# Per-group broadcast buffers for the routing scalars in the expert gating step

A Trainium2 kernel in raw Bass, reviewed for correctness before it was run.

## The reference

~~~python
import numpy as np
import jax
import jax.numpy as jnp
def _softmax(x, axis=-1):
    return jax.nn.softmax(x, axis=axis)
def _gelu(x):
    return jax.nn.gelu(x, approximate=True)
def _silu(x):
    return jax.nn.silu(x)
def _sigmoid(x):
    return jax.nn.sigmoid(x)
def _layernorm(x, axis=-1, eps=1e-05):
    m = jnp.mean(x, axis=axis, keepdims=True)
    v = jnp.var(x, axis=axis, keepdims=True)
    return (x - m) / jnp.sqrt(v + eps)
def _scatter_add(tgt, idx, src, axis=0):
    return tgt.at[idx].add(src)
def _segment_sum(src, seg, n):
    return jax.ops.segment_sum(src, seg, n)
kernel_name = 'mk_macaron_d1_jaxref_r4_e3b5d6'
def setup_inputs(seed: int=0):
    np.random.seed(seed)
    _w = jnp.asarray
    def _L0_attn_setup():
        import jax, jax.numpy as jnp
        import numpy as np
        DIM = 512
        H = 4
        KD = 512
        VD = 256
        DK = KD // H
        DV = VD // H
        LOW = 16
        NORMALIZER = 16.0
        EPS = 1e-05
        CHUNK = 64
        B, L = (2, 1024)
        def _chunk_gla(q, k, v, gk):
            b_, h_, l_, dk = q.shape
            dv = v.shape[-1]
            nc = l_ // CHUNK
            scale = dk ** (-0.5)
            def to_chunks(t):
                d = t.shape[-1]
                return t.reshape(b_, h_, nc, CHUNK, d).transpose(2, 0, 1, 3, 4)
            qc, kc, vc, gc = map(to_chunks, (q, k, v, gk))
            mask = jnp.tril(jnp.ones((CHUNK, CHUNK), bool))
            def step(S, inp):
                qi, ki, vi, gi = inp
                b = jnp.cumsum(gi, axis=-2)
                qe = qi * jnp.exp(b) * scale
                kd = ki * jnp.exp(-b)
                A = jnp.einsum('bhcd,bhsd->bhcs', qe, kd)
                A = jnp.where(mask, A, 0.0)
                o = jnp.einsum('bhcs,bhsv->bhcv', A, vi) + jnp.einsum('bhcd,bhdv->bhcv', qe, S)
                blast = b[..., -1:, :]
                S_new = jnp.exp(blast)[..., 0, :, None] * S + jnp.einsum('bhcd,bhcv->bhdv', ki * jnp.exp(blast - b), vi)
                return (S_new, o)
            S0 = jnp.zeros((b_, h_, dk, dv), q.dtype)
            _, outs = jax.lax.scan(step, S0, (qc, kc, vc, gc))
            return outs.transpose(1, 2, 0, 3, 4).reshape(b_, h_, l_, dv)
        key = jax.random.key(seed)
        ks = jax.random.split(key, 10)
        s = 0.02
        return {'x': jax.random.normal(ks[0], (B, L, DIM), jnp.float32), 'Wq': jax.random.normal(ks[1], (DIM, KD), jnp.float32) * s, 'Wk': jax.random.normal(ks[2], (DIM, KD), jnp.float32) * s, 'Wv': jax.random.normal(ks[3], (DIM, VD), jnp.float32) * s, 'Wgk1': jax.random.normal(ks[4], (DIM, LOW), jnp.float32) * s, 'Wgk2': jax.random.normal(ks[5], (LOW, KD), jnp.float32) * s, 'bgk2': jnp.zeros((KD,), jnp.float32), 'Wg': jax.random.normal(ks[6], (DIM, VD), jnp.float32) * s, 'Wnorm': jnp.ones((DV,), jnp.float32), 'Wo': jax.random.normal(ks[7], (VD, DIM), jnp.float32) * s}
    _L0_attn_in = _L0_attn_setup()
    def _L0_ffn_setup():
        import jax, jax.numpy as jnp
        import numpy as np
        TOP_K = 8
        NEG_INF = -1000000000.0
        key = jax.random.key(seed)
        ks = jax.random.split(key, 6)
        B, S, H, I, E, G, GS = (1, 512, 512, 352, 64, 8, 8)
        sc = 0.02
        return {'hidden_states': jax.random.normal(ks[0], (B, S, H), jnp.float32), 'gate_w': jax.random.normal(ks[1], (E, H), jnp.float32) * sc, 'mask_up_w': jax.random.normal(ks[2], (G, H, GS), jnp.float32) * sc, 'gate_proj_w': jax.random.normal(ks[3], (G, I, H), jnp.float32) * sc, 'up_proj_w': jax.random.normal(ks[4], (G, I, H), jnp.float32) * sc, 'down_proj_w': jax.random.normal(ks[5], (G, H, I), jnp.float32) * sc, 'inv_map': jnp.arange(G * GS, dtype=jnp.int64).reshape(G, GS)}
    _L0_ffn_in = _L0_ffn_setup()
    _d = {'L0_attn_x': _L0_attn_in['x'], 'L0_attn_Wq': _L0_attn_in['Wq'], 'L0_attn_Wk': _L0_attn_in['Wk'], 'L0_attn_Wv': _L0_attn_in['Wv'], 'L0_attn_Wgk1': _L0_attn_in['Wgk1'], 'L0_attn_Wgk2': _L0_attn_in['Wgk2'], 'L0_attn_bgk2': _L0_attn_in['bgk2'], 'L0_attn_Wg': _L0_attn_in['Wg'], 'L0_attn_Wnorm': _L0_attn_in['Wnorm'], 'L0_attn_Wo': _L0_attn_in['Wo'], 'L0_ffn_gate_w': _L0_ffn_in['gate_w'], 'L0_ffn_mask_up_w': _L0_ffn_in['mask_up_w'], 'L0_ffn_gate_proj_w': _L0_ffn_in['gate_proj_w'], 'L0_ffn_up_proj_w': _L0_ffn_in['up_proj_w'], 'L0_ffn_down_proj_w': _L0_ffn_in['down_proj_w'], 'L0_ffn_inv_map': _L0_ffn_in['inv_map']}
    _x0 = _d['L0_attn_x']
    _d['L0_attn_x'] = jax.random.normal(jax.random.fold_in(jax.random.key(seed), 1), (2, 1024, 512), dtype=_x0.dtype)
    del _x0
    return _d
def reference(L0_attn_x, L0_attn_Wq, L0_attn_Wk, L0_attn_Wv, L0_attn_Wgk1, L0_attn_Wgk2, L0_attn_bgk2, L0_attn_Wg, L0_attn_Wnorm, L0_attn_Wo, L0_ffn_gate_w, L0_ffn_mask_up_w, L0_ffn_gate_proj_w, L0_ffn_up_proj_w, L0_ffn_down_proj_w, L0_ffn_inv_map):
    def _L0_attn_ref(x, Wq, Wk, Wv, Wgk1, Wgk2, bgk2, Wg, Wnorm, Wo):
        import jax, jax.numpy as jnp
        import numpy as np
        DIM = 512
        H = 4
        KD = 512
        VD = 256
        DK = KD // H
        DV = VD // H
        LOW = 16
        NORMALIZER = 16.0
        EPS = 1e-05
        CHUNK = 64
        B, L = (2, 1024)
        def _chunk_gla(q, k, v, gk):
            b_, h_, l_, dk = q.shape
            dv = v.shape[-1]
            nc = l_ // CHUNK
            scale = dk ** (-0.5)
            def to_chunks(t):
                d = t.shape[-1]
                return t.reshape(b_, h_, nc, CHUNK, d).transpose(2, 0, 1, 3, 4)
            qc, kc, vc, gc = map(to_chunks, (q, k, v, gk))
            mask = jnp.tril(jnp.ones((CHUNK, CHUNK), bool))
            def step(S, inp):
                qi, ki, vi, gi = inp
                b = jnp.cumsum(gi, axis=-2)
                qe = qi * jnp.exp(b) * scale
                kd = ki * jnp.exp(-b)
                A = jnp.einsum('bhcd,bhsd->bhcs', qe, kd)
                A = jnp.where(mask, A, 0.0)
                o = jnp.einsum('bhcs,bhsv->bhcv', A, vi) + jnp.einsum('bhcd,bhdv->bhcv', qe, S)
                blast = b[..., -1:, :]
                S_new = jnp.exp(blast)[..., 0, :, None] * S + jnp.einsum('bhcd,bhcv->bhdv', ki * jnp.exp(blast - b), vi)
                return (S_new, o)
            S0 = jnp.zeros((b_, h_, dk, dv), q.dtype)
            _, outs = jax.lax.scan(step, S0, (qc, kc, vc, gc))
            return outs.transpose(1, 2, 0, 3, 4).reshape(b_, h_, l_, dv)
        b_, l_, _ = x.shape
        def heads(t, d):
            return t.reshape(b_, l_, H, d).transpose(0, 2, 1, 3)
        q = heads(x @ Wq, DK)
        k = heads(x @ Wk, DK)
        v = heads(x @ Wv, DV)
        gk = heads(x @ Wgk1 @ Wgk2 + bgk2, DK)
        gk = jax.nn.log_sigmoid(gk) / NORMALIZER
        o = _chunk_gla(q, k, v, gk)
        o = o.transpose(0, 2, 1, 3)
        g = (x @ Wg).reshape(b_, l_, H, DV)
        rms = o * jax.lax.rsqrt(jnp.mean(o * o, axis=-1, keepdims=True) + EPS) * Wnorm
        o = rms * (g * jax.nn.sigmoid(g))
        return o.reshape(b_, l_, VD) @ Wo
    def _L0_ffn_ref(hidden_states, gate_w, mask_up_w, gate_proj_w, up_proj_w, down_proj_w, inv_map):
        import jax, jax.numpy as jnp
        import numpy as np
        TOP_K = 8
        NEG_INF = -1000000000.0
        B, S, H = hidden_states.shape
        x = hidden_states.reshape(-1, H)
        N = x.shape[0]
        E = gate_w.shape[0]
        scores = jax.nn.softmax(x @ gate_w.T, axis=-1)
        topk_w, topk_idx = jax.lax.top_k(scores, TOP_K)
        w_e = jnp.zeros((N, E), x.dtype).at[jnp.arange(N)[:, None], topk_idx].add(topk_w)
        flat = w_e[:, inv_map]
        scalar = flat.sum(-1)
        soft = jax.nn.softmax(jnp.where(flat == 0, NEG_INF, flat), axis=-1)
        xg = x[:, None, :] + jnp.einsum('ngi,ghi->ngh', soft, mask_up_w)
        g = jnp.einsum('ngh,gih->ngi', xg, gate_proj_w)
        u = jnp.einsum('ngh,gih->ngi', xg, up_proj_w)
        a = jax.nn.silu(g) * u
        d = jnp.einsum('ngi,ghi->ngh', a, down_proj_w)
        y = jnp.einsum('ng,ngh->nh', scalar, d)
        return y.reshape(B, S, H)
    x = L0_attn_x
    x = x + 0.5 * _L0_ffn_ref(_layernorm(x, axis=-1), L0_ffn_gate_w, L0_ffn_mask_up_w, L0_ffn_gate_proj_w, L0_ffn_up_proj_w, L0_ffn_down_proj_w, L0_ffn_inv_map)
    x = x + _L0_attn_ref(_layernorm(x, axis=-1), L0_attn_Wq, L0_attn_Wk, L0_attn_Wv, L0_attn_Wgk1, L0_attn_Wgk2, L0_attn_bgk2, L0_attn_Wg, L0_attn_Wnorm, L0_attn_Wo)
    x = x + 0.5 * _L0_ffn_ref(_layernorm(x, axis=-1), L0_ffn_gate_w, L0_ffn_mask_up_w, L0_ffn_gate_proj_w, L0_ffn_up_proj_w, L0_ffn_down_proj_w, L0_ffn_inv_map)
    return x
_drawn_inputs = setup_inputs
def setup_inputs(seed=0):
    import zlib
    import numpy as np
    out = dict(_drawn_inputs(seed))
    spreads = {'L0_attn_bgk2': (0.0, 0.8), 'L0_attn_Wnorm': (1.0, 0.6)}
    factors = {'L0_attn_Wgk1': 8.0,
     'L0_attn_Wgk2': 8.0,
     'L0_ffn_gate_w': 8.0,
     'L0_ffn_mask_up_w': 8.0,
     'L0_ffn_gate_proj_w': 6.664,
     'L0_ffn_up_proj_w': 6.701,
     'L0_ffn_down_proj_w': 6.565}
    for name, (base, spread) in spreads.items():
        noise = np.random.default_rng([zlib.crc32(name.encode()), seed]).standard_normal(out[name].shape)
        drawn = base * np.exp(spread * noise) if base else spread * noise
        out[name] = jnp.asarray(drawn.astype(out[name].dtype))
    for name, factor in factors.items():
        out[name] = (out[name] * factor).astype(out[name].dtype)
    return out
~~~

## The kernel before

This version passed the check below.

Parts that the change does not touch are left out, as marked.

~~~python
from contextlib import ExitStack
import numpy as np
import concourse.bass as bass
from concourse import mybir
ALU = mybir.AluOpType
ACT = mybir.ActivationFunctionType
AX = mybir.AxisListType
F32 = mybir.dt.float32
F32R = mybir.dt.float32r
I32 = mybir.dt.int32
P = 128
TOK = 2048
D = 512
KC = D // P
NB = 512
BLOCKS = TOK // NB
NT = NB // P
E = 64
HE = E // 2
G = 8
GS = E // G
I = 352
HALF = G * I // 2 // P
CH = 2 * HALF
TOPK = 8
H = 4
DV = 64
LOW = 16
CK = 64
NCK = NB // CK
Q = 32
NQ = P // Q
EPS = 1e-5
SCALE = float(P) ** -0.5
NORM = 1.0 / 16.0
GW = 2 * P * KC
W_LO, W_M, WW = GW, 2 * GW, 2 * GW + 2 * P
SLABS = 7
S_VG, S_QK, S_WO = 0, 2, 6
PHASES = 8
BLK = (0, 1, 2, 0, 3, 1, 2, 3)
FINAL = (False, False, False, True, False, True, True, True)
ATT = {1: 0, 2: 1, 4: 2, 5: 3}
LN_R = (0, 1, 3, 5, 6, 8, 10, 11)
LN_T = (2, 4, 7, 9)
SLOTS = 3 * CH
def phase_a(b):
    return BLK.index(b)
def att_phase(t):
    return (1, 2, 4, 5)[t]
def build(nc, x, wgu, wdn, wat, w_gate, w_mup, w_gk1, w_gk2, bgk, wnorm, inv, c_id, c_mask, c_reset, c_iota, c_rank, out):
    with ExitStack() as ctx:
        def sb(name, shape, dt=F32):
            return ctx.enter_context(nc.sbuf_tensor(name, shape, dt))
        def sem(name):
            return ctx.enter_context(nc.semaphore(name))
        scr_w = nc.dram_tensor("scr_w", (CH, P, WW), F32, kind="Internal").ap()
        scr_d = nc.dram_tensor("scr_d", (CH, P, 2 * D), F32, kind="Internal").ap()
        scr_s = nc.dram_tensor("scr_s", (2, G, NB), F32, kind="Internal").ap()
        wt = sb("wt", [P, 2, WW], F32R)
        dt = sb("dt", [P, 2, 2 * D], F32R)
        tw = sb("tw", [P, 2, 2 * GW], F32R)
        x_res = sb("x_res", [P, 3, NT, D])
        x_hi = sb("x_hi", [P, 2, NQ, KC, NT, Q], F32R)
        x_lo = sb("x_lo", [P, 2, NQ, KC, NT, Q], F32R)
        softT = sb("softT", [P, 2, 2, NB], F32R)
        s_bc = sb("s_bc", [P, 4, NB])
        a_hi = sb("a_hi", [P, 2, NT, NQ, Q], F32R)
        a_lo = sb("a_lo", [P, 2, NT, NQ, Q], F32R)
        scal = sb("scal", [P, NT, G])
        scal_sq = sb("scal_sq", [P, NT * G])
        sig = sb("sig", [P, NB])
        act_t = sb("act_t", [P, NB])
        gate_s = sb("gate_s", [P, KC, 2 * E], F32R)
        k1_s = sb("k1_s", [P, KC, P], F32R)
        gk2_s = sb("gk2_s", [P, D], F32R)
        zs = sb("zs", [P, NB], F32R)
        og = sb("og", [P, 2, 2, 2, P], F32R)
        bias = sb("bias", [P, H])
        wn = sb("wn", [P, DV])
        ident = sb("ident", [P, P])
        fold_m = sb("fold_m", [P, 2 * E])
        reset = sb("reset", [P, NB])
        perm_i = sb("perm_i", [P, E], I32)
        perm_w = sb("perm_w", [P, E])
        rank = sb("rank", [P, 2, E])
        iota = sb("iota", [P, 1])
        cut = sb("cut", [P, NT])
        stats = sb("stats", [P, NT, 6])
        mv = sb("mv", [P, NT, 2])
        ve = sb("ve", [P, NT])
# ... lines 92 to 96 left out
        top = sb("top", [P, NT, TOPK])
        tb = sb("tb", [P, 6, NB])
        b_all = sb("b_all", [P, H, NB])
        q_all = sb("q_all", [P, H, NB])
        k_all = sb("k_all", [P, H, NB])
        k2t = sb("k2t", [P, NT, P])
        scm = sb("scm", [P, 2, NT, P])
# ... lines 104 to 129 left out
        route = tb_flat[:, 5 * NT * E:5 * NT * E + NT * 2 * P].rearrange("p (t c) -> p t c", t=NT)
        lgT = tb_flat[:, 5 * NT * E + NT * 2 * P:5 * NT * E + NT * 2 * P + NB].rearrange(
            "p (i b t) -> p i b t", i=NT, b=NQ)
        gated_sq = tb_flat[:, 0:2 * NB].rearrange("p (j v b t) -> p j v b t", j=NQ, v=2, b=NQ)
        soft_hi, soft_lo = (route[:, 2 * i:2 * i + 2, 0:P].rearrange("p h (i t) -> p h i t", i=NT) for i in range(2))
        e_pos, e_neg, e_rest = tb[:, 0:2, :], tb[:, 2:4, :], tb[:, 4:6, :]
# ... lines 136 to 138 left out
        bank = [ctx.enter_context(nc.psum_tensor(f"bank{i}", [P, NB], F32)) for i in range(8)]
        YB, GB, UB, W0, W1 = bank[0:4], bank[4], bank[5], bank[6], bank[7]
        def g_bank(n):
            return YB[2 * n - 2] if n in (1, 2) else GB
        def u_bank(n):
            return YB[2 * n - 1] if n in (1, 2) else UB
        def first_w(c):
            return (wt, tw)[c % 4 // 2][:, c % 2, 0:2 * GW]
        ld_id, ld_gate, ld_mup, ld_perm, ld_const, ld_mask = (
            sem(n) for n in ("ld_id", "ld_gate", "ld_mup", "ld_perm", "ld_const", "ld_mask"))
        ld_x = [sem(f"ld_x{i}") for i in range(5)]
        ld_x0 = [sem(f"ld_x0_{i}") for i in range(NT)]
        shift_ok = sem("shift_ok")
        gate_hi_ok, gate_ok, decay_hi, decay_ok = (sem(n) for n in ("gate_hi_ok", "gate_ok", "decay_hi", "decay_ok"))
        fold_ok = sem("fold_ok")
        raw_gu_in = [sem(f"raw_gu_in{i}") for i in range(2)]
        raw_d_in = [sem(f"raw_d_in{i}") for i in range(2)]
        raw_t_in = sem("raw_t_in")
        w_in = [sem(f"w_in{i}") for i in range(2)]
        d_in = [sem(f"d_in{i}") for i in range(2)]
        st_w = [sem(f"st_w{i}") for i in range(4)]
        st_m = [sem(f"st_m{i}") for i in range(2)]
        st_d = [sem(f"st_d{i}") for i in range(2)]
        st_out, st_last = [sem(f"st_out{i}") for i in range(NT)], sem("st_last")
        gu_hi_ok, gu_lo_ok, d_hi_ok, d_lo_ok, t_hi_ok, t_lo_ok = (
            sem(n) for n in ("gu_hi_ok", "gu_lo_ok", "d_hi_ok", "d_lo_ok", "t_hi_ok", "t_lo_ok"))
        m_mm, m_raw_ok, m_top_ok, m_ok = (sem(n) for n in ("m_mm", "m_raw_ok", "m_top_ok", "m_ok"))
        s_in, st_s = [sem(f"s_in{i}") for i in range(2)], sem("st_s")
        pool_init, setup_hi, setup_lo = (sem(n) for n in ("pool_init", "setup_hi", "setup_lo"))
        zero_ok = sem("zero_ok")
        g_ok, u_ok, d_used, sig_ok, t1_ok, t2_ok, a_hi_ok, a_lo_ok, x_ok = (
            sem(n) for n in ("g_ok", "u_ok", "d_used", "sig_ok", "t1_ok", "t2_ok", "a_hi_ok", "a_lo_ok", "x_ok"))
        stats_ok, mv_ok, ve_ok, rstd_ok, xn_ok, xT_ok, sq_ok, x_hi_ok, x_lo_ok = (
            sem(n) for n in ("stats_ok", "mv_ok", "ve_ok", "rstd_ok", "xn_ok", "xT_ok", "sq_ok", "x_hi_ok", "x_lo_ok"))
        sq_in = [sem(f"sq_in{i}") for i in range(2)]
        soft_in = [sem(f"soft_in{i}") for i in range(2)]
        logit_ok, logit_cp, folded, rmax_ok, exp_ok, gmax_ok, gexp_ok, route_ok, routeT_ok, route_cp = (
            sem(n) for n in ("logit_ok", "logit_cp", "folded", "rmax_ok", "exp_ok", "gmax_ok",
                             "gexp_ok", "route_ok", "routeT_ok", "route_cp"))
        scalT_ok = sem("scalT_ok")
        dve_step = sem("dve_step")
        vg_mm, vt_ok, gt_ok, gtw_ok, z1_ok, zs_hi_ok, zs_ok, z_mm, zmin_ok, zabs_ok, zexp_ok, zln_ok = (
            sem(n) for n in ("vg_mm", "vt_ok", "gt_ok", "gtw_ok", "z1_ok", "zs_hi_ok", "zs_ok", "z_mm", "zmin_ok",
                             "zabs_ok", "zexp_ok", "zln_ok"))
        scan_ok, rest_ok, e_ok, q_mm, k_mm, q_cp, k_cp, qe_ok, kd_ok, k2_ok = (
            sem(n) for n in ("scan_ok", "rest_ok", "e_ok", "q_mm", "k_mm", "q_cp", "k_cp", "qe_ok", "kd_ok", "k2_ok"))
        k2T_ok, k2_cp, sc_ok, sc_cp, sc_mask, upd_ok, state_ok, o_ok, o_cp, ms_ok, rr_ok, og_ok = (
            sem(n) for n in ("k2T_ok", "k2_cp", "sc_ok", "sc_cp", "sc_mask", "upd_ok", "state_ok", "o_ok", "o_cp", "ms_ok",
                             "rr_ok", "og_ok"))
        y_ok = sem("y_ok")
        og_sq, og_in = sem("og_sq"), [sem(f"og_in{i}") for i in range(2)]
        og_hi_ok, og_lo_ok, wo_ok, x2_ok = (sem(n) for n in ("og_hi_ok", "og_lo_ok", "wo_ok", "x2_ok"))
        x_t = x.rearrange("(b t p) d -> b p t d", p=P, t=NT)
        out_t = out.rearrange("(b t p) d -> b p t d", p=P, t=NT)
        N_CONST = 5
# ... lines 194 to 199 left out
            return x_res[:, b % 3, :, :]
        def turned(s):
            return x_lo[:, s, :, :, :, :].bitcast(F32)
        def by_quarter(a):
            return a.rearrange("p i b t -> p b i t")
        def in_order(a):
            return a.rearrange("p (b i t) -> p b i t", b=NQ, i=NT)
        def stat_slot(p):
            return 27 if p - 1 in ATT else 21
        def norm_slot(p):
            return 31 if p - 1 in ATT else 24
        def split_slot(p):
            return 36 if p - 1 in ATT else 33
        def routing_slot(p, k):
            return k if p == 0 or p - 1 not in ATT or k < 38 else (None if k == 38 else k - 1)
        def router_src(p):
            return q_all[:] if p == phase_a(3) else xr(BLK[p])
        def chunk(n):
            p, i = n // CH, n % CH
            return CH - 1 - i if p % 2 else i
        def group_rows(c):
            j, half = c // 2, c % 2
            ends = [r for r in range(32, P, 32) if (j * P + r) % I == 0]
            return [(half * (G // 2) + (j * P + r0) // I, r0, r1) for r0, r1 in zip([0] + ends, ends + [P])]
        def s_fill(n):
            return 16 * sum(len(group_rows(chunk(i))) for i in range(n % 2, n + 1, 2))
        def step_of(k):
            return {31: 5, 32: 1, 33: 2}.get(k, (k - 30) % 6)
        SPLIT = {4: S_VG, 9: S_VG + 1, 18: S_QK, 20: S_QK + 1, 24: S_QK + 2, 26: S_QK + 3, 28: S_WO}
        block = ctx.enter_context(nc.Block())
        @block.sync
        def _(sp):
            def raw_gate_up(c):
                j, half = c // 2, c % 2
                wait(sp, gu_lo_ok, c - 1)
                sp.dma_start(raw_gu[:, half, :], wgu[half, j]).then_inc(raw_gu_in[half], 16)
            def raw_down(c):
                j, half = c // 2, c % 2
                wait(sp, d_lo_ok, c - 1)
                sp.dma_start(raw_d[:, half, :], wdn[half, j]).then_inc(raw_d_in[half], 16)
            def load_w(p, i):
                n = p * CH + i
                c = chunk(n)
                half = c % 2
                if p == 1 and i < 6:
                    sp.wait_ge(st_w[c % 4], 16 * len(range(c % 4, CH, 4)))
                if p == 1 and i < 4:
                    sp.wait_ge(st_m[half], 16 * HALF)
                sp.wait_ge(u_ok, n - 1)
                sp.dma_start(wt[:, half, :].bitcast(F32), scr_w[c]).then_inc(w_in[half], 16)
            def load_d(p, i):
                n = p * CH + i
                c = chunk(n)
                half = c % 2
                if p == 1 and i < 4:
# ... lines 255 to 283 left out
            for c in range(2, CH):
# ... lines 285 to 291 left out
                if c in (4, 7):
                    b = (4, 7).index(c) + 1
                    sp.dma_start(xr(b), x_t[b]).then_inc(ld_x[b], 16)
            for p in range(1, PHASES):
                for c in range(CH):
                    if c == 4 and p in ATT:
# ... lines 298 to 300 left out
                    if c > 2:
                        load_d(p, c - 1)
                    if c == (12 if p in ATT else 10) and p + 1 < PHASES:
                        move_squares(LN_R[p + 1], (p + 1) % 2)
                    if c == 17 and p + 1 < PHASES:
                        move_soft(p + 1, 0)
                    if p == 3 and c == 2:
# ... lines 308 to 316 left out
            for i in range(NT):
                sp.wait_ge(x_ok, PHASES * NT - NT + i + 1)
                sp.dma_start(out_t[3][:, i, :], xr(3)[:, i, :]).then_inc(st_last, 16)
            for i in range(NT):
# ... lines 321 to 323 left out
        def _(pool):
# ... lines 325 to 342 left out
            def first_scales():
                for i, n in ((0, 1), (1, 1), (2, 2)):
# ... lines 345 to 350 left out
                    for j in range(i, i + n):
                        nc.gpsimd.tensor_scalar(shift[:, j:j + 1], mv[:, j, 0:1], rstd[:, j:j + 1], -1.0, ALU.mult, ALU.mult).then_inc(shift_ok, 1)
            def store_w(c):
                pool.wait_ge(gu_lo_ok, c + 1)
# ... lines 355 to 366 left out
            def first_slab(t):
                if t == 0:
                    pool.wait_ge(decay_ok, 1)
                else:
                    pool.wait_ge(o_ok, t * H)
                load_t(t, S_VG)
            def attention(t, q):
# ... lines 374 to 379 left out
                nc.gpsimd.tensor_tensor(
                    gt[:].rearrange("p t (h v) -> p (t h) v", h=H), gt[:].rearrange("p t (h v) -> p (t h) v", h=H),
                    wn[:].unsqueeze(1).broadcast_to([P, NT * H, DV]), ALU.mult).then_inc(gtw_ok, 1)
                for n in range(S_QK + 2, SLABS):
                    load_t(t, n)
# ... lines 385 to 406 left out
            for c in range(CH):
# ... lines 408 to 422 left out
                if c == 8:
                    nc.gpsimd.memset(scm[:], 0.0).then_inc(zero_ok, 1)
                    nc.gpsimd.memset(vtz[:], 0.0).then_inc(zero_ok, 1)
                    pool.wait_ge(zero_ok, 3)
            for q in range(1, PHASES):
                if q in ATT:
                    first_slab(ATT[q])
                if FINAL[q - 1]:
                    store_out(q - 1)
                if q in ATT:
                    attention(ATT[q], q)
                if q + 1 < PHASES:
                    rstd_of(LN_R[q + 1])
                if q in ATT:
                    attention_tail(ATT[q], q)
                elif q + 1 < PHASES:
                    move_soft(q + 1, 2)
        @block.scalar
        def _(act):
# ... lines 442 to 455 left out
            def t_hi(t, s):
# ... lines 457 to 462 left out
                elif t == 0:
                    act.wait_ge(u_ok, CH)
                    act.wait_ge(st_w[2 + s], 16 * len(range(2 + s, CH, 4)))
                else:
                    act.wait_ge(wo_ok, t * NT)
                copy(tw[:, n % 2, 0:GW], raw_t).then_inc(t_hi_ok, 1)
# ... lines 469 to 487 left out
            def router(p, k):
# ... lines 489 to 503 left out
                elif k == 46:
                    act.wait_ge(scalT_ok, p + 1)
                    act.dma_start(scr_s[p % 2].rearrange("g (b i t) -> b i g t", b=NQ, i=NT), scal_sq[:]).then_inc(st_s, 16)
                elif k in (49, 50) and p == 0:
                    i = k - 49
# ... lines 509 to 519 left out
            def attention(t, k, q):
# ... lines 521 to 547 left out
                elif 22 <= k <= 29:
                    h = (k - 22) // 2
                    if k % 2 == 0:
                        act.wait_ge(q_mm, t * H + h + 1)
                        wait(act, o_ok, t * H)
                        copy(q_all[:, h, :], W1[:]).then_inc(q_cp, 1)
                    else:
                        act.wait_ge(k_mm, t * H + h + 1)
                        wait(act, k2T_ok, t * H)
# ... lines 557 to 569 left out
                            act.wait_ge(zero_ok, 3)
                        b = W0[:].rearrange("p (t c) -> p t c", t=NT)
                        copy(scm[0:CK, h % 2, :, 0:CK], b[0:CK, :, 0:CK])
                        copy(scm[CK:P, h % 2, :, CK:P], b[CK:P, :, CK:P]).then_inc(sc_cp, 1)
                if k in (40, 46, 52, 58):
                    h = (k - 40) // 6
                    act.wait_ge(o_ok, t * H + h + 1)
                    if h == 0:
                        act.wait_ge(sq_ok, LN_R[q + 1] * NT)
                    b = W0[:].rearrange("p (t c) -> p t c", t=NT)
                    copy(o_all[0:CK, :, cols(h, DV)], b[0:CK, :, 0:DV])
                    copy(o_all[CK:P, :, cols(h, DV)], b[CK:P, :, DV:2 * DV]).then_inc(o_cp, 1)
            def attention_end(t, k):
                if k in (0, 1):
                    act.wait_ge(og_in[k], 32 * (t + 1))
                    copy(ogT(t)[:, 0, :, 2 * k:2 * k + 2, :, :], ogT(t)[:, 1, :, 2 * k:2 * k + 2, :, :].bitcast(F32)).then_inc(og_hi_ok, 1)
            def pieces(n):
                q, k = n // SLOTS, n % SLOTS
                if q - 1 in ATT:
                    attention_end(ATT[q - 1], k)
                if q in ATT:
                    attention(ATT[q], k, q)
                if q + 1 < PHASES:
                    router(q + 1, k)
            def load_s(n):
                p, c = n // CH, chunk(n)
                if n % CH < 2:
                    act.wait_ge(st_s, 16 * (p + 1))
                for g, r0, r1 in group_rows(c):
                    act.dma_start(s_bc[r0:r1, n % 2, :], scr_s[p % 2, g, :].partition_broadcast(r1 - r0)).then_inc(s_in[n % 2], 16)
            def silu(n):
                act.wait_ge(g_ok, n + 1)
                wait(act, t1_ok, n)
                nc.scalar.activation(sig[:], g_bank(n)[:], ACT.Silu).then_inc(sig_ok, 1)
            def round_a(n):
                act.wait_ge(t2_ok, n + 1)
                wait(act, d_used, n - 1)
                copy(by_quarter(a_hi[:, n % 2, :, :, :]), in_order(act_t[:])).then_inc(a_hi_ok, 1)
            def decay_weights():
                act.wait_ge(ld_const, 16 * N_CONST)
                act.wait_ge(zero_ok, 1)
                k1v = k1_s[:].rearrange("p k (r a e) -> p k r a e", r=4, a=2)
                copy(k1v[:, :, :, 0, :], raw_k1.unsqueeze(2).broadcast_to([P, KC, 4, LOW]))
                copy(gk2_s[:], raw_k2).then_inc(decay_hi, 1)
            act.dma_start(ident[:], c_id).then_inc(ld_id, 16)
            act.dma_start(raw_gate, w_gate).then_inc(ld_gate, 16)
            act.dma_start(raw_mup.rearrange("p k h e -> p k (h e)"), w_mup).then_inc(ld_mup, 16)
            act.dma_start(perm_i[:], inv.partition_broadcast(P)).then_inc(ld_perm, 16)
            act.dma_start(iota[:], c_iota).then_inc(ld_perm, 16)
            act.dma_start(rank[:, 0, :], c_rank.partition_broadcast(P)).then_inc(ld_perm, 16)
            first_norm(0)
            first_norm(1)
            first_hi(0)
            first_norm(2)
# ... lines 624 to 626 left out
            copy(gate_s[:, :, 0:E], raw_gate).then_inc(gate_hi_ok, 1)
            first_hi(2)
            first_hi(3)
            act.wait_ge(ld_mup, 16)
            for half in range(2):
                copy(mup[:, half, :, :].rearrange("p k (r e) -> p k r e", r=4)[:, :, 0:3, :],
                     raw_mup[:, :, half, :].unsqueeze(2).broadcast_to([P, KC, 3, HE])).then_inc(setup_hi, 1)
            gu_hi(0)
            gu_hi(1)
            for k in range(37, 41):
                router(0, k)
            m_top(0)
            gu_hi(2)
            act.dma_start(raw_k1, w_gk1).then_inc(ld_const, 16)
            act.dma_start(raw_k2[0:6 * LOW, :], w_gk2).then_inc(ld_const, 16)
            act.dma_start(reset[:], c_reset).then_inc(ld_const, 16)
            act.dma_start(bias[:], bgk).then_inc(ld_const, 16)
            act.dma_start(wn[:], wnorm.partition_broadcast(P)).then_inc(ld_const, 16)
            gu_hi(3)
            router(0, 45)
            act.wait_ge(pool_init, 1)
            nc.scalar.activation(warm[:], mhalf[:, 0:1], ACT.Silu)
            router(0, 46)
            m_top(1)
            load_s(0)
            router(0, 49)
            router(0, 50)
            load_s(1)
            for p in range(PHASES):
                for c in range(CH):
                    n = p * CH + c
                    if n != 3:
                        silu(n)
                    if n == 2:
                        gu_hi(4)
                    pieces(3 * n)
                    pieces(3 * n + 1)
                    round_a(n)
                    if n == 2:
                        silu(3)
                    if n < 3:
                        m_top(n + 2)
                    elif p == 0 and 3 < c < CH - 1:
                        m_top(c + 1)
                    if n + 2 < PHASES * CH:
                        load_s(n + 2)
                    if n == 5:
                        decay_weights()
                    if p == 0:
                        d_hi(c)
                        if 1 < c < CH - 3:
                            gu_hi(c + 3)
                    pieces(3 * n + 2)
        @block.vector
        def _(dve):
            def tt(dst, a, b, op):
                return nc.vector.tensor_tensor(dst, a, b, op)
            steps = [0]
            def step(ins):
                steps[0] += 1
                ins.then_inc(dve_step, 1)
                dve.wait_ge(dve_step, steps[0])
            def bcast(ap, n):
                return ap.unsqueeze(len(ap.shape)).broadcast_to(list(ap.shape) + [n])
            def gu_lo(c):
                half = c % 2
                dve.wait_ge(gu_hi_ok, c + 1)
                w = first_w(c)
                tt(w[:, GW:2 * GW], raw_gu[:, half, :], w[:, 0:GW].bitcast(F32), ALU.subtract).then_inc(gu_lo_ok, 1)
            def d_lo(c):
# ... lines 697 to 703 left out
            def m_mask(c):
# ... lines 705 to 708 left out
                tt(m_raw.rearrange("p (a c) -> p a c", a=2), W0[:, 0:2 * P].rearrange("p (a c) -> p a c", a=2),
                   mask[:, c // 2, :].unsqueeze(1).broadcast_to([P, 2, P]), ALU.mult).then_inc(m_raw_ok, 1)
            def m_rest(c):
                half = c % 2
# ... lines 713 to 720 left out
            def norm(r, i, src):
                dve.wait_ge(mv_ok, r * NT + i + 1)
                dve.wait_ge(rstd_ok, r * NT + i + 1)
                nc.vector.tensor_scalar(xn[:, i % 2, :], src[:, i, :], mv[:, i, 0:1], rstd[:, i:i + 1],
                                        ALU.subtract, ALU.mult).then_inc(xn_ok, 1)
            def turn_squares(r, i):
                dve.wait_ge(xn_ok, r * NT + i + 1)
# ... lines 728 to 739 left out
            def group_sums(p, sums, picked):
                step(nc.vector.tensor_reduce(sums, picked, AX.X, ALU.add))
                wait(dve, st_s, 16 * p)
                nc.vector.transpose(scal_sq[:], sums).then_inc(scalT_ok, 1)
            def router(p, k):
# ... lines 745 to 749 left out
                if k == stat_slot(p):
                    if not FINAL[p]:
                        dve.wait_ge(ld_x[BLK[p]], 16)
                    else:
                        dve.wait_ge(x2_ok, (BLK[p] + 1) * NT)
                    stats_of(r, 0, src)
# ... lines 756 to 782 left out
                elif k == 41:
                    dve.wait_ge(exp_ok, p + 1)
                    step(nc.vector.tensor_reduce(sm, own, AX.X, ALU.add))
                    step(nc.vector.reciprocal(sm, sm))
                    step(tt(probs, probs, bcast(sm, 2 * E), ALU.mult))
                    for i in range(NT):
                        ins = nc.vector.max(top[:, i, :], own[:, i, :])
# ... lines 790 to 793 left out
                elif k == 42:
                    for i in range(NT):
                        ins = stt(r_a[:, i, :], r_b[:, i, :], top[:, i, TOPK - 1:TOPK], rank[:, 0, :], ALU.is_equal, ALU.mult)
                    step(ins)
                    step(nc.vector.tensor_reduce(cut[:], r_a, AX.X, ALU.max))
                elif k == 43:
# ... lines 800 to 803 left out
                    for i in range(NT):
                        ins = stt(r_a[:, i, :], mapped[:, i, :], top[:, i, TOPK - 1:TOPK], r_a[:, i, :], ALU.is_ge, ALU.mult)
                    step(ins)
                    step(tt(r_c, mapped, r_a, ALU.mult))
                elif k == 44:
                    sums = scal[:].rearrange("p t g -> p (t g)")
                    if p:
                        group_sums(p, sums, r_g[2])
                    step(nc.vector.tensor_scalar(r_a, r_c, 0.0, -1e9, ALU.is_equal, ALU.mult))
                    step(tt(r_a, r_a, r_c, ALU.add))
                    step(nc.vector.tensor_reduce(r_m[:], r_g[0], AX.X, ALU.max))
# ... lines 815 to 817 left out
                elif k == 46:
                    dve.wait_ge(gexp_ok, p + 1)
                    step(nc.vector.tensor_reduce(r_s[:], r_g[1], AX.X, ALU.add))
                    step(nc.vector.reciprocal(r_s[:], r_s[:]))
                    step(tt(r_g[0], r_g[1], bcast(r_s[:], GS), ALU.mult))
                    soft = r_a.rearrange("p t (h e) -> p t h e", h=2)
                    if p:
# ... lines 825 to 836 left out
            def products(t, pair):
# ... lines 838 to 841 left out
                nc.vector.tensor_copy(dec[:, hs, :], e_pos.rearrange("p h (c s) -> p h c s", s=CK)[:, :, :, CK - 1])
                nc.vector.scalar_tensor_tensor(q_all[:, hs, :], q_all[:, hs, :], SCALE, e_pos, ALU.mult, ALU.mult).then_inc(qe_ok, 1)
                tt(b_all[:, hs, :], k_all[:, hs, :], e_neg, ALU.mult).then_inc(kd_ok, 1)
                tt(k_all[:, hs, :], k_all[:, hs, :], e_rest, ALU.mult).then_inc(k2_ok, 1)
            def rest(t, pair):
                hs = slice(2 * pair, 2 * pair + 2)
# ... lines 848 to 851 left out
            def state_of(t, h):
# ... lines 853 to 856 left out
                if t % 2 == 0:
                    step(nc.vector.memset(state[:, h % 2, 0, :], 0.0))
                else:
                    step(nc.vector.tensor_copy(state[:, h % 2, 0, :], carry[:, h, :]))
                dve.wait_ge(upd_ok, t * H + h + 1)
                for c in range(NCK):
                    new = state[:, h % 2, c + 1, :] if c + 1 < NCK else carry[:, h, :]
                    ins = nc.vector.scalar_tensor_tensor(new, state[:, h % 2, c, :], dec[:, h, c:c + 1], u[:, c, :], ALU.mult, ALU.add)
                    if c + 1 < NCK:
                        step(ins)
                    else:
                        ins.then_inc(state_ok, 1)
            def mean_square(t, h):
                o_h = o_all[:, :, cols(h, DV)]
                dve.wait_ge(o_cp, t * H + h + 1)
                wait(dve, og_ok, t * H + h)
                step(tt(sq[:], o_h, o_h, ALU.mult))
                step(nc.vector.tensor_reduce(ms[:], sq[:], AX.X, ALU.add))
                nc.vector.tensor_scalar(ms[:], ms[:], 1.0 / DV, EPS, ALU.mult, ALU.add).then_inc(ms_ok, 1)
            def gated(t, h):
                o_h = o_all[:, :, cols(h, DV)]
                dve.wait_ge(rr_ok, t * H + h + 1)
                step(tt(o_h, o_h, bcast(rr[:], DV), ALU.mult))
                if h == 0:
                    dve.wait_ge(gtw_ok, t + 1)
                tt(o_h, o_h, gt[:, :, cols(h, DV)], ALU.mult).then_inc(og_ok, 1)
            def attention(t, k, q):
                r, s, xb = LN_T[t], (q + 1) % 2, xr(t)
# ... lines 885 to 924 left out
                elif k in (22, 23):
                    for h in (2 * k - 44, 2 * k - 43):
                        nc.vector.tensor_tensor_scan(b_all[:, h, :], reset[:], zmin[:, h, :], 0.0, ALU.mult, ALU.add).then_inc(scan_ok, 1)
                elif k == 24:
                    rest(t, 0)
# ... lines 930 to 958 left out
            def flush(p):
# ... lines 960 to 966 left out
                for i in range(NT):
                    if i + 1 < NT:
                        dve.wait_ge(y_ok, p * (NT - 1) + i + 1)
                    else:
                        dve.wait_ge(d_used, (p + 1) * CH)
                    nc.vector.scalar_tensor_tensor(xb[:, i, :], YB[i][:], 0.5, xb[:, i, :], ALU.mult, ALU.add).then_inc(x_ok, 1)
            def pieces(n):
                q, k = n // SLOTS, n % SLOTS
                if q == PHASES:
                    return
                if k == 2 and q:
                    flush(q - 1)
                if q - 1 in ATT:
                    attention_end(ATT[q - 1], k)
                if q in ATT:
                    attention(ATT[q], k, q)
                if q + 1 < PHASES:
                    router(q + 1, k)
            def gate(n):
                dve.wait_ge(u_ok, n + 1)
                wait(dve, a_lo_ok, n)
                dve.wait_ge(sig_ok, n + 1)
                tt(act_t[:], u_bank(n)[:], sig[:], ALU.mult).then_inc(t1_ok, 1)
                dve.wait_ge(t1_ok, n + 1)
                dve.wait_ge(s_in[n % 2], s_fill(n))
                tt(act_t[:], s_bc[:, n % 2, :], act_t[:], ALU.mult).then_inc(t2_ok, 1)
            def rest_a(n):
                dve.wait_ge(t2_ok, n + 1)
                dve.wait_ge(a_hi_ok, n + 1)
                tt(by_quarter(a_lo[:, n % 2, :, :, :]), in_order(act_t[:]), by_quarter(a_hi[:, n % 2, :, :, :]).bitcast(F32),
                   ALU.subtract).then_inc(a_lo_ok, 1)
            def decay_rests():
                dve.wait_ge(decay_hi, 1)
                k1v = k1_s[:].rearrange("p k (r a e) -> p k r a e", r=4, a=2)
                tt(k1v[:, :, :, 1, :], raw_k1.unsqueeze(2).broadcast_to([P, KC, 4, LOW]), k1v[:, :, :, 0, :].bitcast(F32), ALU.subtract)
                rows = slice(4 * LOW, 6 * LOW)
                tt(gk2_s[rows, :], raw_k2[rows, :], gk2_s[rows, :].bitcast(F32), ALU.subtract).then_inc(decay_ok, 1)
            def first_stats(i):
                dve.wait_ge(ld_x0[i], 16)
                stats_of(LN_R[0], i, xr(0))
            for i in range(NT):
                first_stats(i)
            for i in range(NT):
                first_low(i)
                if i == 1:
                    dve.wait_ge(gate_hi_ok, 1)
                    tt(gate_s[:, :, E:2 * E], raw_gate, gate_s[:, :, 0:E].bitcast(F32), ALU.subtract).then_inc(gate_ok, 1)
            dve.wait_ge(setup_hi, 2)
            for half in range(2):
                mp = mup[:, half, :, :].rearrange("p k (r e) -> p k r e", r=4)
# ... lines 1017 to 1021 left out
            step(nc.vector.tensor_copy(perm_w[:], perm_i[:]))
            step(nc.vector.tensor_scalar(rank[:, 1, :], perm_w[:], 0.0, float(E), ALU.is_lt, ALU.mult))
            step(tt(perm_w[:], perm_w[:], rank[:, 1, :], ALU.add))
            nc.vector.tensor_scalar(rank[:, 1, :], perm_w[:], -1.0, float(E), ALU.mult, ALU.add)
            nc.vector.tensor_scalar(fold_m[:, E:2 * E], perm_w[:], iota[:, 0:1], None, ALU.is_equal).then_inc(fold_ok, 1)
            gu_lo(1)
# ... lines 1028 to 1038 left out
            gu_lo(3)
            for p in range(PHASES):
                for c in range(CH):
                    n = p * CH + c
# ... lines 1043 to 1066 left out
                    pieces(3 * n + 3)
            flush(PHASES - 1)
        @block.tensor
        def _(pe):
# ... lines 1071 to 1085 left out
            def router(p, k):
# ... lines 1087 to 1097 left out
                elif k == 38:
                    if p:
                        pe.wait_ge(rmax_ok, p)
                        done = sum(q < p - 1 for q in ATT)
                        wait(pe, x2_ok, done * NT)
                        if p - 1 in ATT:
# ... lines 1104 to 1115 left out
                elif k in (49, 50) and p == 0:
                    i = k - 49
                    pe.wait_ge(route_ok, 1)
                    if i == 0:
                        pe.wait_ge(rmax_ok, 1)
                    else:
                        pe.wait_ge(m_raw_ok, 2)
                    for j in range(NT):
                        ins = nc.tensor.transpose((W1, W0)[i][:, cols(j)], route[:, j, cols(i)], ident[:])
                    ins.then_inc(routeT_ok, 1)
            def attention(t, k, q):
                r, s = LN_T[t], (q + 1) % 2
                def slab(s):
                    n = t * SLABS + s
                    pe.wait_ge(t_lo_ok, n + 1)
                    w = tw[:, n % 2, :].rearrange("p (a k c) -> p a k c", a=2, k=2 if s < S_QK else KC)
                    return w[:, 0, :, :], w[:, 1, :, :]
                if k in (13, 14, 15, 16):
                    i = k - 13
                    if i == 0:
                        pe.wait_ge(x_lo_ok, (r + 1) * NT)
                        if t:
                            pe.wait_ge(x2_ok, t * NT)
                        else:
                            pe.wait_ge(m_raw_ok, CH)
                    else:
                        pe.wait_ge(gt_ok, t * NT + i)
                    for kk in range(KC):
# ... lines 1144 to 1156 left out
                elif k in (16, 17, 18, 19):
# ... lines 1158 to 1160 left out
                    elif h == 1:
                        pe.wait_ge(gt_ok, (t + 1) * NT)
                    else:
                        pe.wait_ge(zabs_ok, t * H + h - 1)
                    mm((W1, W0)[h % 2][:], gk2_s[:, cols(h)], zs[:], start=True, stop=True).then_inc(z_mm, 1)
# ... lines 1166 to 1263 left out
            def loaded(p, i):
                if p == 0:
                    pe.wait_ge(gu_lo_ok, i + 1)
                elif i > 1:
                    pe.wait_ge(w_in[chunk(p * CH + i) % 2], 16 * ((p - 1) * (HALF - 1) + i // 2))
            def down(n):
                p, i = n // CH, n % CH
# ... lines 1271 to 1304 left out
            for p in range(PHASES):
# ... lines 1306 to 1309 left out
                for i in range(CH):
# ... lines 1311 to 1323 left out
                    if n > 2:
                        pe.wait_ge(t1_ok, n if n > 3 else 1)
                        main(UB, P, p, c)
                    if p == 0:
# ... lines 1328 to 1345 left out
def kernel(**inputs):
# ... lines 1347 to 1364 left out
    arrays = {
# ... lines 1366 to 1372 left out
        "w_gk2": np.tile(f["attn_Wgk2"], (6, 1)),
# ... lines 1374 to 1384 left out
    args = [nc.dram_tensor(k, v.shape, mybir.dt.from_np(v.dtype), kind="ExternalInput").ap() for k, v in arrays.items()]
    out = nc.dram_tensor("out", (TOK, D), F32, kind="ExternalOutput").ap()
# ... lines 1387 to 1390 left out
~~~

## The change

Each chunk of 128 expert rows is multiplied by a per-group routing scalar broadcast over partitions. Until now every chunk reloaded its own rows from `scr_s`, although a group spans several chunks of one half. The change keeps two full 128-partition group rows per half in `s_bc[P, 2, 2, NB]`, numbers the groups in visiting order with `s_number`, and loads group `m + 2` of a half when group `m` has had its last use (`s_last`). The vector engine multiplies a chunk that straddles two groups in partition pieces given by `s_parts`, so far fewer broadcast DMAs are issued.

~~~diff
--- before.py
+++ after.py
@@ -63,9 +63,9 @@
         x_res = sb("x_res", [P, 3, NT, D])
         x_hi = sb("x_hi", [P, 2, NQ, KC, NT, Q], F32R)
         x_lo = sb("x_lo", [P, 2, NQ, KC, NT, Q], F32R)
         softT = sb("softT", [P, 2, 2, NB], F32R)
-        s_bc = sb("s_bc", [P, 4, NB])
+        s_bc = sb("s_bc", [P, 2, 2, NB])
         a_hi = sb("a_hi", [P, 2, NT, NQ, Q], F32R)
         a_lo = sb("a_lo", [P, 2, NT, NQ, Q], F32R)
         scal = sb("scal", [P, NT, G])
         scal_sq = sb("scal_sq", [P, NT * G])
@@ -162,9 +162,9 @@
         st_out, st_last = [sem(f"st_out{i}") for i in range(NT)], sem("st_last")
         gu_hi_ok, gu_lo_ok, d_hi_ok, d_lo_ok, t_hi_ok, t_lo_ok = (
             sem(n) for n in ("gu_hi_ok", "gu_lo_ok", "d_hi_ok", "d_lo_ok", "t_hi_ok", "t_lo_ok"))
         m_mm, m_raw_ok, m_top_ok, m_ok = (sem(n) for n in ("m_mm", "m_raw_ok", "m_top_ok", "m_ok"))
-        s_in, st_s = [sem(f"s_in{i}") for i in range(2)], sem("st_s")
+        s_in, st_s = [[sem(f"s_in{h}_{i}") for i in range(2)] for h in range(2)], sem("st_s")
         pool_init, setup_hi, setup_lo = (sem(n) for n in ("pool_init", "setup_hi", "setup_lo"))
         zero_ok = sem("zero_ok")
         g_ok, u_ok, d_used, sig_ok, t1_ok, t2_ok, a_hi_ok, a_lo_ok, x_ok = (
             sem(n) for n in ("g_ok", "u_ok", "d_used", "sig_ok", "t1_ok", "t2_ok", "a_hi_ok", "a_lo_ok", "x_ok"))
@@ -220,10 +220,16 @@
         def group_rows(c):
             j, half = c // 2, c % 2
             ends = [r for r in range(32, P, 32) if (j * P + r) % I == 0]
             return [(half * (G // 2) + (j * P + r0) // I, r0, r1) for r0, r1 in zip([0] + ends, ends + [P])]
-        def s_fill(n):
-            return 16 * sum(len(group_rows(chunk(i))) for i in range(n % 2, n + 1, 2))
+        def s_number(n, g):
+            p, i = n // CH, g % (G // 2)
+            return p * (G // 2) + (G // 2 - 1 - i if p % 2 else i)
+        def s_last(n):
+            now = {s_number(n, g) for g, _, _ in group_rows(chunk(n))}
+            return sorted(now if n + 2 >= (n // CH + 1) * CH else now - {s_number(n + 2, g) for g, _, _ in group_rows(chunk(n + 2))})
+        def s_parts(c):
+            return [(g, a, b) for g, r0, r1 in group_rows(c) for a, b in (((32, 64), (64, P)) if (r0, r1) == (32, P) else ((r0, r1),))]
         def step_of(k):
             return {31: 5, 32: 1, 33: 2}.get(k, (k - 30) % 6)
         SPLIT = {4: S_VG, 9: S_VG + 1, 18: S_QK, 20: S_QK + 1, 24: S_QK + 2, 26: S_QK + 3, 28: S_WO}
         block = ctx.enter_context(nc.Block())
@@ -590,14 +596,14 @@
                 if q in ATT:
                     attention(ATT[q], k, q)
                 if q + 1 < PHASES:
                     router(q + 1, k)
-            def load_s(n):
-                p, c = n // CH, chunk(n)
-                if n % CH < 2:
+            def load_s(half, m):
+                p, i = m // (G // 2), m % (G // 2)
+                if i == 0:
                     act.wait_ge(st_s, 16 * (p + 1))
-                for g, r0, r1 in group_rows(c):
-                    act.dma_start(s_bc[r0:r1, n % 2, :], scr_s[p % 2, g, :].partition_broadcast(r1 - r0)).then_inc(s_in[n % 2], 16)
+                g = half * (G // 2) + (G // 2 - 1 - i if p % 2 else i)
+                act.dma_start(s_bc[:, half, m % 2, :], scr_s[p % 2, g, :].partition_broadcast(P)).then_inc(s_in[half][m % 2], 16)
             def silu(n):
                 act.wait_ge(g_ok, n + 1)
                 wait(act, t1_ok, n)
                 nc.scalar.activation(sig[:], g_bank(n)[:], ACT.Silu).then_inc(sig_ok, 1)
@@ -647,12 +653,14 @@
             act.wait_ge(pool_init, 1)
             nc.scalar.activation(warm[:], mhalf[:, 0:1], ACT.Silu)
             router(0, 46)
             m_top(1)
-            load_s(0)
+            for half in range(2):
+                load_s(half, 0)
             router(0, 49)
             router(0, 50)
-            load_s(1)
+            for half in range(2):
+                load_s(half, 1)
             for p in range(PHASES):
                 for c in range(CH):
                     n = p * CH + c
                     if n != 3:
@@ -667,10 +675,11 @@
                     if n < 3:
                         m_top(n + 2)
                     elif p == 0 and 3 < c < CH - 1:
                         m_top(c + 1)
-                    if n + 2 < PHASES * CH:
-                        load_s(n + 2)
+                    for m in s_last(n):
+                        if m + 2 < PHASES * (G // 2):
+                            load_s(chunk(n) % 2, m + 2)
                     if n == 5:
                         decay_weights()
                     if p == 0:
                         d_hi(c)
@@ -987,10 +996,15 @@
                 wait(dve, a_lo_ok, n)
                 dve.wait_ge(sig_ok, n + 1)
                 tt(act_t[:], u_bank(n)[:], sig[:], ALU.mult).then_inc(t1_ok, 1)
                 dve.wait_ge(t1_ok, n + 1)
-                dve.wait_ge(s_in[n % 2], s_fill(n))
-                tt(act_t[:], s_bc[:, n % 2, :], act_t[:], ALU.mult).then_inc(t2_ok, 1)
+                c = chunk(n)
+                for g, _, _ in group_rows(c):
+                    m = s_number(n, g)
+                    dve.wait_ge(s_in[c % 2][m % 2], 16 * (m // 2 + 1))
+                for g, r0, r1 in s_parts(c):
+                    ins = tt(act_t[r0:r1, :], s_bc[r0:r1, c % 2, s_number(n, g) % 2, :], act_t[r0:r1, :], ALU.mult)
+                ins.then_inc(t2_ok, 1)
             def rest_a(n):
                 dve.wait_ge(t2_ok, n + 1)
                 dve.wait_ge(a_hi_ok, n + 1)
                 tt(by_quarter(a_lo[:, n % 2, :, :, :]), in_order(act_t[:]), by_quarter(a_hi[:, n % 2, :, :, :]).bitcast(F32),
~~~

## The check

The check is the build for the chip, then a run in the instruction-level simulator with its race detector on. The run must end, and the outputs must be finite and agree with the reference within bounds. The ways it can end:

A. it passes
B. a data race: two accesses to the same memory (SBUF, PSUM or DRAM) that nothing orders, a PSUM bank conflict among them
C. a semaphore race: a wait that different increments can meet, or an increment or clear that is not ordered with a wait and can change what the wait sees
D. deadlock or hang: instructions wait on each other for ever, whether the build finds the cycle, the simulator stops, or the run times out
E. NaN or inf turns up in an output or on the way
F. wrong values: finite, but they differ from the reference by more than the check allows
G. a read of memory that was never written or still holds another tile's data, or an access out of bounds
H. the build refuses the kernel: no space, an operand or instruction that the hardware rules do not allow, or a check of the builder such as low-precision accumulation
I. the chip stops the program with an error

## The review, before the run

**Group geometry.** `HALF` is 11, `CH` is 22 and `I` is 352. Boundaries inside a half fall at rows 352, 704 and 1056. Chunk j=2 therefore splits at 96, j=5 at 64 and j=8 at 32; every other chunk has one group. A straddling chunk holds consecutive numbers, so its groups sit in slots of different parity.

**Numbering.** Even phases visit groups 0..3 and odd phases 3..0. `s_number` gives 4p..4p+3 in visiting order for both, because `chunk` reverses in odd phases. Inside a phase, n and n+2 share a half, so the subtraction in `s_last` compares the right chunks. Even-phase releases come at j=2, 5, 8, 10 and odd-phase releases at j=8, 5, 2, 0, so each m is released once. The test `n + 2 >= (n // CH + 1) * CH` covers positions 20 and 21.

**Reuse of `s_bc` slots.** `load_s(chunk(n) % 2, m + 2)` follows `round_a(n)`, which executes `act.wait_ge(t2_ok, n + 1)`. That increment sits on the last multiply of `gate(n)`, the final reader of m. Earlier pieces carry no increment, but DVE is in order and the passing version relies on the same form (`ins = stt(...)` loops followed by `step(ins)`). Safe.

**`s_in` counts.** Slot m%2 of a half receives 16 per load, so group m needs `16 * (m // 2 + 1)`: 16 for m=0 and 1, 32 for m=2 and 3. The next load on a semaphore is issued only after the last wait for the previous value, so no two DMAs share one in flight. Safe.

**Load before use.** In half 0 of phase 0, m=2 is loaded at n=4 and used at n=10; m=3 is loaded at n=10 and used at n=16. Group m=4 is loaded at n=16 (half 0) or 17 (half 1) and first used at n=23 or 22. Group m=5 is loaded at n=20 or 21 and used at n=27 or 26. DVE never waits for a load that ACT issues later.

**The earlier `st_s` wait.** The first load of phase p+1 moves to position 16 of phase p and waits for `16 * (p + 2)`. The matching write is ACT's own router step 46, at slot 46, or 47 when `routing_slot` shifts it. Both slots belong to position 15, which precedes the wait in ACT's stream. Only DMA completion remains, so there is a short stall and no cycle. Loads with i != 0 follow the i == 0 wait in program order.

**`scr_s` overwrite.** Bank p%2 is rewritten for phase p+2 during phase p+1. Every phase-p load has been waited for by DVE through `s_in` before DVE raises the `scalT_ok` that releases this write. Ordered.

**Operand rules.** Partition pieces are 0:96, 96:128, 0:64, 64:128, 0:32, 32:64 and 64:128. `s_parts` cuts 32:128 so that no piece starting at 32 exceeds 32 rows. Both SBUF inputs start on the same partition, so the quadrant hazard on the Trainium skill's VectorE page (DVE Perf Modes) does not arise. All operands are fp32 of shape [rows, 512].

**Initialisation and numerics.** Each load fills all 128 partitions, so no piece reads unwritten bytes. The products are the same as before. The first multiply is still closed by `dve.wait_ge(t1_ok, n + 1)`.

**Resources.** `s_bc` keeps 8 KiB per partition. Two semaphores are added to roughly 136 visible ones, against the 256 on the core, of which some are reserved.

**Least trust.** The old `s_bc` had four slots and the visible code used only two. If an omitted line aliased slots 2 and 3, or still called `s_fill`, the build or the data would break. `raw_t` has the same size, but `first_slab` guards its loads with `decay_ok` and `o_ok`, which points to an attention buffer. No visible line names another user of `s_bc`.

A 87%, B 3%, C 1%, D 2%, E 0.5%, F 2%, G 1%, H 3%, I 0.5%.
Forecast: A.

## The result

The version passed the check. It also gave the right result on a Trainium2 chip.

## An earlier try

An earlier version of this change failed with a semaphore race:

~~~text
SemaphoreRace: DVE (I-3629) waits for semaphore $153 s_in0 >= 16, which can be met by Activation (I-1501) (incremented it to 16) and also by Activation (I-1508) (incremented it to 32): on hardware the wait may pass after either.
~~~

From that version to this one:

~~~diff
--- before.py
+++ after.py
@@ -157,19 +157,19 @@
         w_in = [sem(f"w_in{i}") for i in range(2)]
         d_in = [sem(f"d_in{i}") for i in range(2)]
         st_w = [sem(f"st_w{i}") for i in range(4)]
         st_m = [sem(f"st_m{i}") for i in range(2)]
         st_d = [sem(f"st_d{i}") for i in range(2)]
         st_out, st_last = [sem(f"st_out{i}") for i in range(NT)], sem("st_last")
         gu_hi_ok, gu_lo_ok, d_hi_ok, d_lo_ok, t_hi_ok, t_lo_ok = (
             sem(n) for n in ("gu_hi_ok", "gu_lo_ok", "d_hi_ok", "d_lo_ok", "t_hi_ok", "t_lo_ok"))
         m_mm, m_raw_ok, m_top_ok, m_ok = (sem(n) for n in ("m_mm", "m_raw_ok", "m_top_ok", "m_ok"))
-        s_in, st_s = [sem(f"s_in{i}") for i in range(2)], sem("st_s")
+        s_in, st_s = [[sem(f"s_in{h}_{i}") for i in range(2)] for h in range(2)], sem("st_s")
         pool_init, setup_hi, setup_lo = (sem(n) for n in ("pool_init", "setup_hi", "setup_lo"))
         zero_ok = sem("zero_ok")
         g_ok, u_ok, d_used, sig_ok, t1_ok, t2_ok, a_hi_ok, a_lo_ok, x_ok = (
             sem(n) for n in ("g_ok", "u_ok", "d_used", "sig_ok", "t1_ok", "t2_ok", "a_hi_ok", "a_lo_ok", "x_ok"))
         stats_ok, mv_ok, ve_ok, rstd_ok, xn_ok, xT_ok, sq_ok, x_hi_ok, x_lo_ok = (
             sem(n) for n in ("stats_ok", "mv_ok", "ve_ok", "rstd_ok", "xn_ok", "xT_ok", "sq_ok", "x_hi_ok", "x_lo_ok"))
         sq_in = [sem(f"sq_in{i}") for i in range(2)]
         soft_in = [sem(f"soft_in{i}") for i in range(2)]
         logit_ok, logit_cp, folded, rmax_ok, exp_ok, gmax_ok, gexp_ok, route_ok, routeT_ok, route_cp = (
@@ -596,19 +596,19 @@
                 if q in ATT:
                     attention(ATT[q], k, q)
                 if q + 1 < PHASES:
                     router(q + 1, k)
             def load_s(half, m):
                 p, i = m // (G // 2), m % (G // 2)
                 if i == 0:
                     act.wait_ge(st_s, 16 * (p + 1))
                 g = half * (G // 2) + (G // 2 - 1 - i if p % 2 else i)
-                act.dma_start(s_bc[:, half, m % 2, :], scr_s[p % 2, g, :].partition_broadcast(P)).then_inc(s_in[half], 16)
+                act.dma_start(s_bc[:, half, m % 2, :], scr_s[p % 2, g, :].partition_broadcast(P)).then_inc(s_in[half][m % 2], 16)
             def silu(n):
                 act.wait_ge(g_ok, n + 1)
                 wait(act, t1_ok, n)
                 nc.scalar.activation(sig[:], g_bank(n)[:], ACT.Silu).then_inc(sig_ok, 1)
             def round_a(n):
                 act.wait_ge(t2_ok, n + 1)
                 wait(act, d_used, n - 1)
                 copy(by_quarter(a_hi[:, n % 2, :, :, :]), in_order(act_t[:])).then_inc(a_hi_ok, 1)
             def decay_weights():
@@ -992,19 +992,21 @@
                 if q + 1 < PHASES:
                     router(q + 1, k)
             def gate(n):
                 dve.wait_ge(u_ok, n + 1)
                 wait(dve, a_lo_ok, n)
                 dve.wait_ge(sig_ok, n + 1)
                 tt(act_t[:], u_bank(n)[:], sig[:], ALU.mult).then_inc(t1_ok, 1)
                 dve.wait_ge(t1_ok, n + 1)
                 c = chunk(n)
-                dve.wait_ge(s_in[c % 2], 16 * (1 + max(s_number(n, g) for g, _, _ in group_rows(c))))
+                for g, _, _ in group_rows(c):
+                    m = s_number(n, g)
+                    dve.wait_ge(s_in[c % 2][m % 2], 16 * (m // 2 + 1))
                 for g, r0, r1 in s_parts(c):
                     ins = tt(act_t[r0:r1, :], s_bc[r0:r1, c % 2, s_number(n, g) % 2, :], act_t[r0:r1, :], ALU.mult)
                 ins.then_inc(t2_ok, 1)
             def rest_a(n):
                 dve.wait_ge(t2_ok, n + 1)
                 dve.wait_ge(a_hi_ok, n + 1)
                 tt(by_quarter(a_lo[:, n % 2, :, :, :]), in_order(act_t[:]), by_quarter(a_hi[:, n % 2, :, :, :]).bitcast(F32),
                    ALU.subtract).then_inc(a_lo_ok, 1)
             def decay_rests():
~~~

## Why

**Two loads in flight for one half.** Before the loop ACT issues `load_s(half, 0)` and later `load_s(half, 1)` for each half. Nothing in the printed lines makes ACT wait for the first to land before it issues the second. The earlier try counted both on one semaphore per half, and the race detector stopped it: a wait for `s_in0 >= 16` could be met by the increment to 16 or by the one to 32.

A value of 16 comes from group number 0, since that version waited for `16 * (1 + max(...))`. The two increments named are the first and second on `s_in0`, so they fit groups 0 and 1 of half 0. The Trainium skill's DMA page says completion is not FIFO per issuing engine. If group 1 filled the count, DVE could have multiplied by a slot whose load had not landed.

The version that passed counts per slot: `.then_inc(s_in[half][m % 2], 16)` against `dve.wait_ge(s_in[c % 2][m % 2], 16 * (m // 2 + 1))`. The wait became a loop, because a straddling chunk needs both slots and one maximum no longer covers them.

**One load in flight per semaphore.** Load m + 2 shares a slot and a semaphore with load m. ACT issues it after `round_a(n)`, which holds `act.wait_ge(t2_ok, n + 1)`. `t2_ok` comes from the last multiply of `gate(n)`, after DVE's waits for m. So only load m can meet the wait for m, and m's slot is not overwritten while it is read.

**Releasing only at the last use.** `s_last` subtracts the groups of chunk n + 2, the next chunk of the same half. In phase 0, n = 4 holds groups 0 and 1 and n = 6 holds group 1, so only 0 is released. Releasing every group of the chunk would load group 3 over group 1, which DVE needs until n = 10 (not run).

**The earlier `st_s` wait.** The first load for phase p + 1 now comes at position 16 of phase p; the old code reached it at position 20. ACT itself issues the store it waits for, in routing step 46. That step falls at slot 46, or at slot 47 when `routing_slot` shifts it by one. Both belong to position 15, as `pieces(3 * n + 1)` and `pieces(3 * n + 2)`. The holder therefore precedes the waiter in ACT's order. A step moved to slot 50 would come after ACT's load at position 16, and ACT would wait for its own later DMA (not run).

**Reuse of `scr_s`.** The bank read in phase p is rewritten in phase p + 1. DVE has by then waited for every phase-p load before it raises `scalT_ok`, and ACT waits for `scalT_ok` before the store.

**The pieces.** They touch disjoint partitions of `act_t`, after `dve.wait_ge(t1_ok, n + 1)`, and each load fills all 128 partitions.

**Not settled.** The only failing run shown differs in the semaphores and the wait, so it proves that part alone; the rest is read from code. Whether an uncut piece 32:128 would be refused was not run. The loads fall from 224 to 64 by count, but no timing is shown.

## On a chip

This version also gave the right result on a Trainium2 chip, so the pass does not rest on the simulator alone. That result does not try every order in which DMAs can complete; for that the argument rests on the per-slot semaphores in the code and on the DMA page's rule, one semaphore per in-flight slot.

## The review in hindsight

The forecast was right. The step that decided it is in the paragraph on `s_in`: "The next load on a semaphore is issued only after the last wait for the previous value, so no two DMAs share one in flight." This is the property the earlier try lacked, and the review derived it from `round_a` and the release rule, with the counts 16, 16, 32, 32 worked out.

The paragraph on the earlier `st_s` wait also did real work. It compared the store's slot with the position of the moved wait and so closed the likeliest deadlock.

One weakness is the choice of the least trusted place. The review gave it to a possible hidden user of the old third and fourth slots of `s_bc`, and no run shows one. The visible code had a narrower place: two loads per half can be outstanding from before the loop, and only the `[m % 2]` index keeps their counts apart. The review called this safe without saying what a single semaphore per half would have done.

## What to carry to other kernels

When a change turns one load per use into loads issued ahead, count how many DMAs can be in flight on each semaphore at each wait. If two can, a wait for less than the sum of all their increments does not tell which one landed, even when one engine issued both; give each buffer slot its own semaphore and wait on every slot the step reads. Then check that the next load on a slot is issued only after the last reader of the previous one has signalled. When such a load moves earlier, find the instruction it waits for: if the same engine issues it, confirm that it still comes first, and if another engine does, check that it does not in turn wait for something after the load.
